# A change to a kernel

A Trainium2 kernel in raw Bass. Each change is traced through the code before it is run; then its result is given, and at the end why.

## The inputs

From the reference program:

~~~python
kernel_name = 'mk_prb_d1_jaxref_r8_603534'
_drawn_inputs = setup_inputs
def setup_inputs(seed: int=0):
    np.random.seed(seed)
    _w = jnp.asarray
    def _L0_attn_setup():
        import jax, jax.numpy as jnp
        import numpy as np
        N_HEAD = 16
        MIN_CTX = 32
        FULL_CTX = 128
        def _pruning_ratio(T):
            if T < MIN_CTX:
                return 1.0
            if T >= FULL_CTX:
                return 0.2
            progress = (T - MIN_CTX) / (FULL_CTX - MIN_CTX)
            return 0.5 - 0.3 * progress
        key = jax.random.key(seed)
        ks = jax.random.split(key, 3)
        B, T, C = (2, 256, 128)
        x = jax.random.normal(ks[0], (B, T, C), jnp.float32)
        w_attn = jax.random.normal(ks[1], (3 * C, C), jnp.float32) * 0.02
        b_attn = jnp.zeros((3 * C,), jnp.float32)
        w_proj = jax.random.normal(ks[2], (C, C), jnp.float32) * 0.02
        b_proj = jnp.zeros((C,), jnp.float32)
        return {'x': x, 'w_attn': w_attn, 'b_attn': b_attn, 'w_proj': w_proj, 'b_proj': b_proj}
    _L0_attn_in = _L0_attn_setup()
    def _L0_ffn_setup():
        import jax, jax.numpy as jnp
        import numpy as np
        B, S, D_MODEL, D_FF, E, R, TOP_K = (4, 256, 128, 512, 8, 16, 2)
        key = jax.random.key(seed)
        ks = jax.random.split(key, 9)
        sd = 1.0 / np.sqrt(D_MODEL)
        return {'hidden_states': jax.random.normal(ks[0], (B, S, D_MODEL), jnp.float32), 'wi': jax.random.normal(ks[1], (D_FF, D_MODEL), jnp.float32) * sd, 'bi': jax.random.normal(ks[2], (D_FF,), jnp.float32) * 0.01, 'wo': jax.random.normal(ks[3], (D_MODEL, D_FF), jnp.float32) * (1.0 / np.sqrt(D_FF)), 'bo': jax.random.normal(ks[4], (D_MODEL,), jnp.float32) * 0.01, 'lora_A': jax.random.normal(ks[5], (E, R, D_MODEL), jnp.float32) * sd, 'lora_B': jax.random.normal(ks[6], (E, D_FF, R), jnp.float32) * 0.02, 'gate_w': jax.random.normal(ks[7], (E, D_MODEL), jnp.float32) * sd, 'gate_b': jax.random.normal(ks[8], (E,), jnp.float32) * 0.01}
    _L0_ffn_in = _L0_ffn_setup()
    _d = {'L0_attn_x': _L0_attn_in['x'], 'L0_attn_w_attn': _L0_attn_in['w_attn'], 'L0_attn_b_attn': _L0_attn_in['b_attn'], 'L0_attn_w_proj': _L0_attn_in['w_proj'], 'L0_attn_b_proj': _L0_attn_in['b_proj'], 'L0_ffn_wi': _L0_ffn_in['wi'], 'L0_ffn_bi': _L0_ffn_in['bi'], 'L0_ffn_wo': _L0_ffn_in['wo'], 'L0_ffn_bo': _L0_ffn_in['bo'], 'L0_ffn_lora_A': _L0_ffn_in['lora_A'], 'L0_ffn_lora_B': _L0_ffn_in['lora_B'], 'L0_ffn_gate_w': _L0_ffn_in['gate_w'], 'L0_ffn_gate_b': _L0_ffn_in['gate_b']}
    _x0 = _d['L0_attn_x']
    _d['L0_attn_x'] = jax.random.normal(jax.random.fold_in(jax.random.key(seed), 1), (8, 512, 128), dtype=_x0.dtype)
    del _x0
    return _d
def setup_inputs(seed=0):
    import zlib
    import numpy as np
    out = dict(_drawn_inputs(seed))
    spreads = {'L0_attn_b_attn': (0.0, 0.531), 'L0_attn_b_proj': (0.0, 0.1)}
    factors = {'L0_attn_w_attn': 8.0,
     'L0_attn_w_proj': 3.586,
     'L0_ffn_bi': 8.0,
     'L0_ffn_bo': 6.371,
     'L0_ffn_gate_b': 23.412}
    for name, (base, spread) in spreads.items():
        noise = np.random.default_rng([zlib.crc32(name.encode()), seed]).standard_normal(out[name].shape)
        drawn = base * np.exp(spread * noise) if base else spread * noise
        out[name] = jnp.asarray(drawn.astype(out[name].dtype))
    for name, factor in factors.items():
        out[name] = (out[name] * factor).astype(out[name].dtype)
    return out
~~~

## The kernel

This version passes the check below. Parts that the changes do not touch are left out, as marked.

~~~python
from contextlib import ExitStack
import concourse.bass as bass
from concourse import mybir
F32 = mybir.dt.float32
BF16 = mybir.dt.bfloat16
ALU = mybir.AluOpType
ACT = mybir.ActivationFunctionType
AX = mybir.AxisListType.X
P = 128
B, T, C = 8, 512, 128
XN = 3
NH, HD = 16, 8
NA = T // P
HALF = ((0, 1), (2, 3))
FF, NE, R = 512, 8, 16
NF = FF // P
# ... lines 17 to 26 left out
AIM = KEEP - SLACK / 2 + 0.5
PADS = SLACK
# ... lines 29 to 35 stand in the diff
UNITS = [(a, h, 4 // w) for a, w in ((0, 1), (1, 2), (2, 4), (3, 4)) for h in range(0, NH, 4 // w)]
NU = len(UNITS)
LAST = [max(u for u in range(NU) if UNITS[u][0] == a) for a in range(NA)]
HEADS_TO = [sum(x[2] for x in UNITS[:u + 1]) for u in range(NU)]
OFF = [P * a * (a + 1) // 2 for a in range(NA + 1)]
FOFF = [sum(T - P * x for x in range(c)) for c in range(NA + 1)]
NS_RING, NT_RING, NM_RING = 3, 2, 2
NBANKS = NM_RING + NT_RING + NS_RING + 1
NA_RING, NP_RING = 7, 6
LAG_T, LAG_P = 4, 5
OUT_LAG = 0
TAIL = 13
# ... lines 48 to 53 stand in the diff
def ffn_jobs(z, masks, hidden, downs):
    return [("z", z, "act"), ("mask0", masks[0], "dve"), ("mask1", masks[1], "dve")] + \
        [(f"h{f}{j}", hidden[f] + j, "act") for f in range(NF) for j in range(2)] + \
# ... lines 57 to 64 stand in the diff
    "moments": 0, "root": 0, "norm": 1, "xt": 2, "q": 4, "k": 14, "rest_q": 4, "second_q": 5, "third_q": 6,
    "rest_k": 14, "second_k": 15, "third_k": 16, "s0": 5, "s1": 6, "s2": 7, "s3": 8, "scan0": 6, "scan1": 7,
# ... lines 67 to 70 left out
    "replace0_wide": 26, "top1_wide": 26, "replace1_wide": 27, "last": 29, "mask_2": 30, "mask_3": 32,
# ... lines 72 to 101 left out
        self.at, self.number, self.bank, self.before, self.reads = {}, {}, {}, {}, {}
        self.last = {}
# ... lines 104 to 133 left out
def build(nc, x, w_attn, b_attn, w_proj, b_proj, wi, bi, wo, bo, lora_a, lora_b, gate_w, gate_b, out):
    ctx = ExitStack()
    with ctx:
        def sb(name, shape, dt=F32):
            return ctx.enter_context(nc.sbuf_tensor(name, shape, dt))
        def sem(name):
            return ctx.enter_context(nc.semaphore(name))
        ident = sb("ident", [P, P])
# ... lines 142 to 157 left out
        raw_bi = raw[0:NF, 2304:2432]
        raw_bias = raw[0:3, 2432:2560]
# ... lines 160 to 166 stand in the diff
        wv = sb("wv", [C, P + NE])
        wi_t = sb("wi_t", [C, FF])
        wo_t = sb("wo_t", [P, NF, C])
        b_t = sb("b_t", [NE * R, FF])
        a_t = sb("a_t", [C, NE * R])
        wp_t = sb("wp_t", [P, C])
# ... lines 173 to 175 left out
        v_row = sb("v_row", [1, C])
# ... lines 177 to 185 left out
        xn = sb("xn", [P, NA, C])
        xnt = sb("xnt", [C, 2, T])
        qk32 = sb("qk32", [P, 2, T])
        parts = sb("parts", [P, 2, 3, T], BF16)
# ... lines 190 to 200 stand in the diff
        above = sb("above", [P, NA])
        step_to = sb("step_to", [P, NA])
# ... lines 203 to 227 left out
        z = sb("z", [P, T])
        zm = sb("zm", [P, 2, T])
# ... lines 230 to 241 stand in the diff
        res = sb("res", [P, NA, C])
        head0 = [tile[0:HD, :, :].rearrange("d a c -> d (a c)") for tile in (res, down)]
        def bank(name):
            return ctx.enter_context(nc.psum_tensor(name, [P, 512], F32))
        ps_s = [bank(f"ps_s{i}") for i in range(NS_RING)]
        ps_t = [bank(f"ps_t{i}") for i in range(NT_RING)]
        ps_o = bank("ps_o")
        ps_m = [bank(f"ps_m{i}") for i in range(NM_RING)]
        banks = ps_m + ps_t + [ps_o] + ps_s
# ... lines 251 to 259 left out
        weighed, summed, taken = s["weighed"], s["summed"], s["taken"]
        m_full, act_read, dve_read = s["m_full"], s["act_read"], s["dve_read"]
        varred, rooted, xn_done, topped, halved, split, stacked = s["varred"], s["rooted"], s["xn_done"], s["topped"], s["halved"], s["split"], s["stacked"]
        less_done, exp_done, hot_wide = s["less_done"], s["exp_done"], s["hot_wide"]
        scanned, nf_done, selected, mask_done = s["scanned"], s["nf_done"], s["selected"], s["mask_done"]
# ... lines 265 to 272 left out
        def run_block():
            plan = Plan()
            def into(m):
                return m % 2
            at = plan.slot
# ... lines 278 to 280 left out
            def wait_full(eng, name, k):
                eng.wait_ge(m_full, full(name, k))
            def wait_read(eng, name, k):
                who, n = plan.reads[name, k]
                eng.wait_ge(act_read if who == "act" else dve_read, n)
            def groups_to(u):
                return NG * (u // NU) + GROUP_OF[u % NU] + 1
            def m_bank(name, k):
                return banks[plan.bank[name, k]]
# ... lines 290 to 296 stand in the diff
                def _(sp):
                    def fetch(m):
# ... lines 299 to 304 left out
                    def make_stacks(m):
# ... lines 306 to 309 left out
                        for lo, hi, done in ((0, 2 * P, halved), (2 * P, T, stacked)) if m == 0 else ((0, T, stacked),):
                            for t in range(2):
                                sp.wait_ge(split, 2 * m + t + 1)
                                stack, part = ((qs, Q_PART), (ks, K_PART))[t]
                                for j in range(len(part)):
                                    sp.dma_start(stack[8 * j:8 * j + 8, into(m), :, lo:hi],
                                                 parts[:, t, part[j], lo:hi]).then_inc(done, 16)
                    def make_first_heads(m):
                        wait_full(sp, "s3", m - 1)
                        for t in range(2):
                            sp.wait_ge(split, 2 * m + t + 1)
                            part = (Q_PART, K_PART)[t]
# ... lines 322 to 343 left out
                    for j in range(2):
                        sp.dma_start(bias_rows[0:3, j, :, :], bias_part[:, j, :, :, :]).then_inc(w_rows, 16)
# ... lines 346 to 362 left out
                def _(pool):
                    chain = [0]
                    def link(ins):
                        chain[0] += 1
                        ins.then_inc(pool_chain, 1)
                        pool.wait_ge(pool_chain, chain[0])
# ... lines 369 to 376 left out
                    link(nc.gpsimd.memset(ident16[:, :], 0.0))
                    link(nc.gpsimd.affine_select(out=ident16[:, :], in_=ident16[:, :], compare_op=ALU.not_equal,
                                                 fill=1.0, base=0, pattern=[[-1, P]], channel_multiplier=1))
                    link(nc.gpsimd.memset(causal[:, :], 0.0))
                    link(nc.gpsimd.affine_select(out=causal[:, :], in_=causal[:, :], compare_op=ALU.is_ge,
                                                 fill=-BIG, base=0, pattern=[[-1, P]], channel_multiplier=1))
                    link(nc.gpsimd.iota(query[:, :], pattern=[[P, NA]], base=1, channel_multiplier=1,
                                        allow_small_or_imprecise_dtypes=True))
                    link(nc.gpsimd.iota(pad_no[:, :, :], pattern=[[0, NA], [1, PADS]], base=KEEP - SLACK, channel_multiplier=0,
# ... lines 386 to 391 stand in the diff
                            for stack in (qs, ks):
                                nc.gpsimd.memset(stack[:, 1].rearrange("p h t -> p (h t)").bitcast(F32), 0.0)\
                                    .then_inc(zeroed_1, 1)
                        if t == at("root", n):
# ... lines 396 to 408 left out
                            nc.gpsimd.tensor_tensor(shift[:, :], minus_mean[:, :], rstd[:, :], ALU.mult).then_inc(centred, 1)
                        for j in range(2):
                            if t == at(("rest_q", "rest_k")[j], n):
# ... lines 412 to 416 left out
                            if t == at(("third_q", "third_k")[j], n):
                                pool.wait_ge(parted, 2 * n + j + 1)
                                nc.gpsimd.tensor_tensor(parts[:, j, 2, :], rest[:, j, :], parts[:, j, 1, :],
                                                        ALU.subtract).then_inc(split, 1)
# ... lines 421 to 427 stand in the diff
                                wait_read(pool, f"f{a}", n)
                                edge = nf[:, OFF[a] + P * a:OFF[a + 1]]
                                nc.gpsimd.tensor_tensor(edge, edge, causal[:, :], ALU.add).then_inc(nf_done, 1)
                            if t != at(f"mask_{a}", n):
                                continue
                            pool.wait_ge(limited, NA * n + a + 1)
                            edge = work[:, a, PADS + P * a:PADS + P * a + P]
                            link(nc.gpsimd.affine_select(out=edge, in_=edge, compare_op=ALU.not_equal, fill=0.0,
                                                         base=0, pattern=[[-1, P]], channel_multiplier=1))
                            if n >= 2:
                                pool.wait_ge(masked, NH * NA * (n - 1))
                            nc.gpsimd.tensor_tensor(mask[:, into(n), OFF[a]:OFF[a + 1]], nf[:, OFF[a]:OFF[a + 1]],
                                                    work[:, a, PADS:PADS + P * (a + 1)], ALU.subtract)\
                                .then_inc(mask_done, 1)
                    for t in range(-AHEAD, end):
                        k, o = divmod(t, NU)
                        if 0 <= k < B:
                            a, h0, g = UNITS[o]
                            w = P * (a + 1)
                            for j in range(g):
                                col = ar[:, t % NA_RING, w * j:w * j + w]
                                pool.wait_ge(masked, NH * NA * k + HEADS_TO[o] - g + j + 1)
# ... lines 450 to 453 left out
                        if 0 <= k < B:
                            for f in range(NF):
                                if o == dict((n, q) for n, q, _ in (FFN_JOBS if k else FIRST_FFN))[f"h{f}1"] + 1:
# ... lines 457 to 462 left out
                                    nc.gpsimd.tensor_tensor(hsum[:, f, :], h[:, 2 * (f % 2), :], h[:, 2 * (f % 2) + 1, :],
                                                            ALU.add).then_inc(h_sum, 1)
                @block.scalar
                def _(act):
                    chain = [0]
                    def link(ins):
                        chain[0] += 1
                        ins.then_inc(act_chain, 1)
                    def copy(dst, src, name, k, last=True, **kw):
                        ins = nc.scalar.activation(dst, src, ACT.Identity, **kw)
                        ins.then_inc(act_read if last else act_chain, 1)
# ... lines 474 to 500 left out
                    def act_prepares(n, t):
# ... lines 502 to 528 left out
                        r, odd = divmod(t - at("search", n), 2)
                        if 0 <= r < ROUNDS_IN and not odd:
                            act.wait_ge(cut_set, (ROUNDS_IN + 1) * n + r + 1)
                            if r == 0:
                                act.wait_ge(nf_done, NA * (n + 1))
                                if n >= 1:
                                    act.wait_ge(mask_done, NA * n)
# ... lines 536 to 540 left out
                    nc.scalar.activation(bqk_dh[:, :].rearrange("t (d h) -> t d h", d=HD),
                                         raw_bias[0:2, :].rearrange("t (h d) -> t d h", d=HD), ACT.Identity).then_inc(b_ready, 1)
                    for t in range(-AHEAD, end):
                        k, o = divmod(t, NU)
                        for name, n in plan.at.get(t, []):
# ... lines 546 to 561 left out
                            elif name in ("q", "k"):
# ... lines 563 to 571 left out
                                copy(qk32[:, j, :], m[:, :], name, n, False, bias=bqk_col[:, j:j + 1],
                                     scale=(SCALE, 1.0)[j])
                                copy(parts[:, j, 0, :], m[:, :], name, n, bias=bqk_col[:, j:j + 1],
                                     scale=(SCALE, 1.0)[j])
# ... lines 576 to 586 stand in the diff
                                    act.wait_ge(less_done, n)
                                if n >= 2:
                                    act.wait_ge(summed, NG * (n - 1))
# ... lines 590 to 597 stand in the diff
                                    wait_read(act, "mask1", n - 1)
                                copy(z[:, :], m[:, :], name, n)
                            elif name[0] == "h":
# ... lines 601 to 604 left out
                                    wait_read(act, "small", 0)
                                nc.scalar.activation(h[:, 2 * (f % 2) + j, :], m[:, :], ACT.Relu, bias=bi_col[:, f:f + 1])\
# ... lines 607 to 615 stand in the diff
                            act.wait_ge(turned, u + 1)
                            if u >= NP_RING:
                                act.wait_ge(summed, groups_to(u - NP_RING))
                            w = P * (a + 1) * g
                            nc.scalar.activation(pr[:, u % NP_RING, 0:w], ps_t[u % NT_RING][:, 0:w], ACT.Exp, scale=-1.0)\
                                .then_inc(weighed, 1)
                        for kk in range(B):
# ... lines 623 to 631 stand in the diff
                def _(pe):
                    def fill(name, n):
# ... lines 634 to 636 left out
                        c = into(n)
                        if name == "w_attn":
# ... lines 639 to 645 left out
                            last = nc.tensor.transpose(m[:, 388:391], raw_bias[:, :], ident[0:3, 0:3])
                        elif name == "w_in":
                            pe.wait_ge(w_in, 16 * NW)
                            for f in range(NF):
                                last = nc.tensor.transpose(m[:, P * f:P * f + P], raw_wi[:, f, :], ident[:, :])
                        elif name == "w_out":
                            pe.wait_ge(w_in, 16 * NW)
                            for f in range(NF):
                                last = nc.tensor.transpose(m[:, P * f:P * f + P], raw_wo[:, P * f:P * f + P], ident[:, :])
                        elif name == "lora_b":
                            pe.wait_ge(w_in, 16 * NW)
                            for f in range(NF):
                                last = nc.tensor.transpose(m[:, P * f:P * f + P],
                                                           raw_b[:, f].rearrange("p e r -> p (e r)"), ident[:, :])
                        elif name == "small":
# ... lines 661 to 664 left out
                            last = nc.tensor.transpose(m[:, 264:268], raw_bi[:, :], ident[0:NF, 0:NF])
                        elif name == "rows":
# ... lines 667 to 670 left out
                            last = nc.tensor.matmul(m[0:1, P:2 * P], bv_col[:, :], wp_t[:, :], start=True, stop=True)
                        elif name == "xt":
                            pe.wait_ge(xn_done, NA * (n + 1))
                            for a in range(NA):
                                last = nc.tensor.transpose(m[:, P * a:P * a + P], xn[:, a, :], ident[:, :])
                        elif name in ("q0", "k0"):
# ... lines 677 to 679 left out
                            last = nc.tensor.matmul(m[0:HD, :], heads[:, :, 0], xnt[:, c, :], start=True, stop=True)
# ... lines 681 to 686 left out
                        elif name in ("v0", "v1"):
# ... lines 688 to 690 left out
                            for a in HALF[int(name[1])]:
                                at = (P + NE) * (a % 2)
                                last = nc.tensor.matmul(m[:, at:at + P + NE], xnt[:, c, P * a:P * a + P], wv[:, :],
                                                        start=True, stop=True)
                        elif name[0] == "s":
                            j = int(name[1])
                            if n <= 1:
                                wait_read(pe, "k0", n)
                                last = nc.tensor.matmul(m[:, 0:T - P * j], head0[1][:, P * j:P * j + P],
                                                        head0[0][:, P * j:T], start=True, stop=True)
                            else:
                                pe.wait_ge(topped, 192 * (n - 1))
                                last = nc.tensor.matmul(m[:, 0:T - P * j], first_heads[:, 1, P * j:P * j + P],
                                                        first_heads[:, 0, P * j:T], start=True, stop=True)
                        elif name == "flag":
                            pe.wait_ge(sel, n + 1)
                            last = nc.tensor.matmul(m[0:1, 0:NA], ones[:, 0:1], bad[:, :], start=True, stop=True)
                        elif name[0] == "f":
                            a = int(name[1])
                            pe.wait_ge(scanned, NA * n + a + 1)
                            for j in range(a + 1):
                                at = FOFF[j] + P * (a - j)
                                last = nc.tensor.transpose(m[:, P * j:P * j + P], ft[:, at:at + P], ident[:, :])
                        elif name == "z":
                            if n == 0:
                                wait_read(pe, "small", 0)
                            last = nc.tensor.matmul(m[:, :], a_t[:, :], xnt[:, n % 2, :], start=True, stop=True)
                        elif name[0:4] == "mask":
# ... lines 719 to 722 left out
                            for a in range(NA):
                                last = nc.tensor.matmul(m[:, P * a:P * a + P], hot_x[:, n % 2, j, a, :], ident16[:, :],
                                                        start=True, stop=True)
                        elif name[0] == "h":
# ... lines 727 to 734 left out
                            last = nc.tensor.matmul(m[:, :], b_t[:, P * f:P * f + P], zm[:, j, :], start=False, stop=True,
                                                    skip_group_check=(j == 1))
                        elif name[0:4] == "down":
                            pe.wait_ge(h_sum, NF * (n + 1))
                            if n == 0:
                                wait_read(pe, "w_out", 0)
# ... lines 741 to 766 stand in the diff
                        last.then_inc(m_full, 1)
                    def wait_early(bank):
                        for i, one in enumerate(banks):
                            if one is bank and i in plan.last:
                                wait_read(pe, *plan.last[i])
                    def score(u):
                        k, o = divmod(u, NU)
                        a, h0, g = UNITS[o]
# ... lines 775 to 779 left out
                        if u < NS_RING:
                            wait_early(ps_s[u])
                        else:
# ... lines 783 to 790 stand in the diff
                        a, h0, g = UNITS[o]
                        pe.wait_ge(shifted, NH * NA * k + HEADS_TO[o])
# ... lines 793 to 796 left out
                        for j in range(g * (a + 1)):
                            last = nc.tensor.transpose(ps_t[u % NT_RING][:, P * j:P * j + P],
                                                       ar[:, u % NA_RING, P * j:P * j + P], ident[:, :])
                        last.then_inc(turned, 1)
                    def weigh(u):
                        k, o = divmod(u, NU)
# ... lines 803 to 822 stand in the diff
                            score(t)
                        if 0 <= t - LAG_T < NU * B:
                            turn(t - LAG_T)
                        for name, n in plan.at.get(t, []):
# ... lines 827 to 829 left out
                @block.vector
                def _(dve):
                    chain = [0]
                    mark = {}
                    def link(ins):
                        chain[0] += 1
                        ins.then_inc(dve_chain, 1)
                        dve.wait_ge(dve_chain, chain[0])
                    def constants():
                        nc.vector.memset(ones[:, :], 1.0).then_inc(w_prep, 1)
                        nc.vector.memset(ks[:, 0].rearrange("p h t -> p (h t)").bitcast(F32), 0.0).then_inc(zeroed, 1)
# ... lines 841 to 848 left out
                        for a in range(NA):
                            link(nc.vector.memset(ft[:, FOFF[a]:FOFF[a] + 1], 0.0))
                            link(nc.vector.memset(row_len[:, a:a + 1], float(P * (a + 1))))
                            link(nc.vector.memset(damp[:, a:a + 1], (1.0 - PART) / (1 if a < 2 else 2)))
                    def bias_parts():
                        dve.wait_ge(w_small, 16 * NW_SMALL)
                        wait_read(dve, "rows", 0)
                        link(nc.vector.tensor_tensor(bias2[:, 0, :], bias2[:, 0, :], v_row[:, :], ALU.add))
                        link(nc.vector.tensor_scalar(bias2[:, 1, :], bias2[:, 1, :], 2.0, None, ALU.mult))
                        for part in range(3):
                            link(nc.vector.tensor_copy(bias_part[:, :, part, 0, :], bias2[:, :, :]))
                            if part < 2:
# ... lines 861 to 867 stand in the diff
                        if i == 0:
                            dve.wait_ge(x_in, 16 * (n + 1))
# ... lines 870 to 881 left out
                    def route_step(n, i):
                        if i < 0:
# ... lines 884 to 888 left out
                            nc.vector.tensor_tensor(logit[:, :, :], no_bias[:, :, :],
                                                    gate_rows[:, :].rearrange("p (o e) -> p o e", o=1)
                                                    .to_broadcast([P, NA, NE]), ALU.add).then_inc(dve_chain, 1)
# ... lines 892 to 898 left out
                        elif i == 1:
                            ins = nc.vector.tensor_tensor(less[:, :, 0:NE], logit[:, :, :], wide(best[:, 0, :]), ALU.subtract)
                        elif i == 2:
                            ins = nc.vector.scalar_tensor_tensor(out=tie[:, :, :], in0=less[:, :, 0:NE], scalar=0.0,
# ... lines 903 to 908 left out
                        elif i == 5:
                            ins = nc.vector.scalar_tensor_tensor(out=logit[:, :, :], in0=hot[:, 0], scalar=-BIG,
# ... lines 911 to 913 left out
                        elif i == 7:
                            ins = nc.vector.tensor_tensor(eq[:, :, :], logit[:, :, :],
                                                          less[:, :, NE:NE + 1].to_broadcast([P, NA, NE]), ALU.is_equal)
                        elif i == 8:
                            ins = nc.vector.tensor_tensor(tie[:, :, :], eq[:, :, :], rank[:, :, :], ALU.mult)
# ... lines 919 to 924 left out
                    def share_step(n, i):
# ... lines 926 to 932 left out
                        else:
                            dve.wait_ge(dve_chain, mark["share"])
                            ins = nc.vector.scalar_tensor_tensor(
                                out=vsum[:, c, :], in0=expd[:, :, NE:NE + 1].rearrange("p a o -> p (a o)"), scalar=1.0,
                                in1=den[:, :], op0=ALU.add, op1=ALU.mult)
# ... lines 938 to 940 left out
                    def forget(n, j):
                        if j == 0 and n >= 1:
                            wait_full(dve, f"f{NA - 1}", n - 1)
# ... lines 944 to 950 stand in the diff
                        nc.vector.tensor_tensor(cut[:, :], greatest[:, :], reach[:, :], ALU.mult).then_inc(cut_set, 1)
                    def search_count(n, r):
                        dve.wait_ge(cut_set, (ROUNDS_IN + 1) * n + r + 1)
                        if r == 0:
                            dve.wait_ge(nf_done, NA * (n + 1))
                            if n >= 1:
                                dve.wait_ge(mask_done, NA * n)
# ... lines 958 to 964 left out
                    def search_step(n, r, i):
                        if i == 0:
                            dve.wait_ge(dve_chain, mark["search"])
                            dve.wait_ge(counted, 2 * ROUNDS_IN * n + 2 * (r + 1))
                            ins = nc.vector.tensor_tensor(step_to[:, :], row_len[:, :], above[:, :], ALU.subtract)
# ... lines 970 to 972 left out
                        elif i == 2:
                            dve.wait_ge(dve_chain, mark["search"])
                            if r < 2:
                                nc.vector.scalar_tensor_tensor(out=cut[:, :], in0=step_to[:, :], scalar=AIM, in1=cut[:, :],
                                                               op0=ALU.mult, op1=ALU.mult).then_inc(cut_set, 1)
                                return
                            ins = nc.vector.scalar_tensor_tensor(out=step_to[:, :], in0=step_to[:, :], scalar=PART * AIM,
                                                                 in1=damp[:, :], op0=ALU.mult, op1=ALU.add)
                        else:
                            dve.wait_ge(dve_chain, mark["search"])
                            nc.vector.tensor_tensor(cut[:, :], cut[:, :], step_to[:, :], ALU.mult).then_inc(cut_set, 1)
# ... lines 984 to 1082 left out
                    nc.vector.memset(qs[:, 0].rearrange("p h t -> p (h t)").bitcast(F32), 0.0).then_inc(zeroed, 1)
                    for t in range(-AHEAD, end):
                        k, o = divmod(t, NU)
                        for name, n in plan.at.get(t, []):
# ... lines 1087 to 1091 left out
                            elif name[0] == "f":
                                a = int(name[1])
                                wait_full(dve, name, n)
                                if n >= 1 and a == 0:
                                    dve.wait_ge(mask_done, NA * n)
# ... lines 1097 to 1099 left out
                            elif name[0:4] == "mask":
# ... lines 1101 to 1106 left out
                                nc.vector.tensor_tensor(zm[:, j, :], m[:, :], z[:, :], ALU.mult).then_inc(dve_read, 1)
                            elif name[0:4] == "down":
                                wait_full(dve, name, n)
                                for a in HALF[int(name[4])]:
                                    ins = nc.vector.scalar_tensor_tensor(
                                        out=down[:, a, :], in0=m[:, P * a:P * a + P], scalar=vsum[:, n % 2, a:a + 1],
                                        in1=xs[:, n % XN, a, :], op0=ALU.mult, op1=ALU.add)
                                ins.then_inc(dve_read, 1)
                            elif name[0:2] == "ot":
                                a = int(name[2])
# ... lines 1117 to 1131 stand in the diff
                                    dve.wait_ge(stored, 32 * n)
                                nc.vector.tensor_tensor(res[:, lo:hi, :].rearrange("p a c -> p (a c)"),
                                                        m[:, 0:P * (hi - lo)],
                                                        down[:, lo:hi, :].rearrange("p a c -> p (a c)"), ALU.add)\
                                    .then_inc(dve_read, 1)
                        small_steps(t, 0)
                        if 0 <= k < B:
                            a, h0, g = UNITS[o]
# ... lines 1140 to 1143 left out
                            if h0 == 0:
                                dve.wait_ge(mask_done, NA * k + a + 1)
                            if g == NH // QUAD:
                                heads = ar[:, t % NA_RING, :].rearrange("p (h t) -> p h t", h=g)
                                chain[0] += 1
                                nc.vector.tensor_tensor(
                                    heads, ps_s[t % NS_RING][:, :].rearrange("p (h t) -> p h t", h=g),
                                    mask[:, k % 2, OFF[a]:OFF[a + 1]].rearrange("p (o t) -> p o t", o=1)
                                    .to_broadcast([P, g, w]), ALU.add).then_inc(dve_chain, 1)
# ... lines 1153 to 1168 left out
                        for n in range(B):
# ... lines 1170 to 1176 left out
                            r, odd = divmod(t - at("search", n), 2)
# ... lines 1178 to 1217 left out
~~~

## The check

Each version is built for the chip and then run in the instruction-level simulator with its race detector on. The run must end, and the outputs must be finite and agree with the reference within bounds. A version can fail by a data race, a semaphore race, a deadlock, NaN or inf, wrong values, a read of memory that it has not written, or a refusal by the build. The simulator fills memory that was never written with NaN and refuses most reads of bytes that still belong to an earlier tile.

## Change 1, to the kernel above

~~~diff
--- before.py
+++ after.py
@@ -29,7 +29,10 @@
 ROUNDS = -(-KEEP // 8)
 WIDE = PADS + T
 VW = HD + 1
-OW = 512 // NH
+OW = 32
+HALF_OW = OW // 2
+PAIR = 41
+OUT_COLS = HALF_OW * NH
 Q_PART = (0, 0, 1, 1, 0, 2)
 K_PART = (0, 1, 0, 1, 2, 0)
 ROWS = 96
@@ -48,6 +51,7 @@
 QUAD = 4
 GROUPS = NH // QUAD
 GROUP_OF = [GROUPS * a + h // QUAD for a, h, g in UNITS]
+ORDER = [8 * (i // 8) + 2 * (i % 4) + i % 8 // 4 for i in range(NH)]
 ENDS_GROUP = [u + 1 == NU or GROUP_OF[u + 1] != GROUP_OF[u] for u in range(NU)]
 PLACE_OF = {(a, h + j): (u, (a + 1) * j) for u, (a, h, g) in enumerate(UNITS) for j in range(g)}
 NG = NA * GROUPS
@@ -57,8 +61,8 @@
         [("down0", downs[0], "dve"), ("down1", downs[1], "dve")]
 FIRST_FFN = ffn_jobs(6, (17, 19), (22, 24, 27, 30), (34, 36))
 FFN_JOBS = ffn_jobs(4, (8, 8), (15, 18, 21, 23), (29, 31))
-OT_AT, YT_AT, PROJ_AT = (12, 19, 36, 50), (17, 22, 39, 52), (40, 55)
-ATT_JOBS = [(f"ot{a}", OT_AT[a], "dve") for a in range(NA)] + [(f"yt{a}", YT_AT[a], "act") for a in range(NA)] + \
+OT_AT, YT_AT, PROJ_AT = (19, 50), (22, 52), (40, 55)
+ATT_JOBS = [(f"ot{a}", OT_AT[a], "dve") for a in range(2)] + [(f"yt{a}", YT_AT[a], "act") for a in range(2)] + \
     [("proj0", PROJ_AT[0], "dve"), ("proj1", PROJ_AT[1], "dve")]
 AHEAD = 26
 FIRST_AT = {
@@ -160,7 +164,7 @@
         bqk_dh = raw[0:2, 2560:2688]
         gate_row = sb("gate_row", [1, NE])
         bias2 = sb("bias2", [1, 2, C])
-        bias_rows = sb("bias_rows", [ROWS, 2, NA - 1, C], BF16)
+        bias_rows = sb("bias_rows", [ROWS, 2, 2, C], BF16)
         ones16 = sb("ones16", [ROWS, P], BF16)
         wq = sb("wq", [C, P])
         wk = sb("wk", [C, P])
@@ -190,11 +194,14 @@
         qs = sb("qs", [ROWS, 2, NH, T], BF16)
         ks = sb("ks", [ROWS, 2, NH, T], BF16)
         first_heads = sb("first_heads", [ROWS, 2, T], BF16)
-        va = sb("va", [P, 2, NA, (NH - 1) * VW + OW])
-        s0 = sb("s0", [P, FOFF[NA]])
+        va = sb("va", [P, 2, NA, NH // 2 * PAIR + VW])
         ft = sb("ft", [P, FOFF[NA]])
         nf = sb("nf", [P, OFF[NA]])
         work = sb("work", [P, NA, WIDE])
+        s0_place = ((0, 0), (1, 0), (2, 0), (1, 3 * P))
+        def s0(j, lo, hi):
+            row, at = s0_place[j]
+            return work[:, row, at + lo:at + hi]
         greatest = sb("greatest", [P, NA])
         damp = sb("damp", [P, NA])
         cut = sb("cut", [P, NA])
@@ -230,12 +237,12 @@
         rest = zm
         h = sb("h", [P, 4, T])
         hsum = sb("hsum", [P, NF, T])
-        bias_part = hsum[0:1, 0:3, :].rearrange("o f t -> o (f t)").bitcast(BF16)[:, 0:6 * (NA - 1) * C]\
-            .rearrange("o (j q a c) -> o j q a c", j=2, q=3, a=NA - 1)
+        bias_part = hsum[0:1, 0:3, :].rearrange("o f t -> o (f t)").bitcast(BF16)[:, 0:12 * C]\
+            .rearrange("o (j q a c) -> o j q a c", j=2, q=3, a=2)
         down = sb("down", [P, NA, C])
         mx = sb("mx", [P, NA_RING, 4])
         pr = sb("pr", [P, NP_RING, T])
-        rec = sb("rec", [P, NH])
+        rec = sb("rec", [P, 2 * NH])
         out_t = sb("out_t", [P, T])
         y = sb("y", [P, NA, NH, HD])
         yt = sb("yt", [P, NA, P])
@@ -290,7 +297,7 @@
             with nc.Block() as block:
                 def store(sp, k, part):
                     wait_read(sp, ("proj0", "proj1")[part], k)
-                    lo, hi = ((0, NA - 1), (NA - 1, NA))[part]
+                    lo, hi = ((0, 2), (2, NA))[part]
                     sp.dma_start(out_d[bass.ds(k, 1), :, lo:hi, :].rearrange("o p a c -> p (o a) c"),
                                  res[:, lo:hi, :]).then_inc(stored, 16)
                 @block.sync
@@ -386,6 +393,8 @@
                                         allow_small_or_imprecise_dtypes=True))
                     link(nc.gpsimd.memset(first_heads[:, :, :].rearrange("p t c -> p (t c)").bitcast(F32), 0.0))
                     link(nc.gpsimd.memset(va[:, :, :, :], 1.0))
+                    for p in range(NH // 2):
+                        link(nc.gpsimd.memset(va[:, :, :, PAIR * p + HALF_OW:PAIR * p + HALF_OW + VW], 0.0))
                     nc.gpsimd.memset(half_mark[:, :], -MARK / 2).then_inc(const, 1)
                     def pool_prepares(n, t):
                         if n == 1 and t == at("root", 0):
@@ -421,7 +430,7 @@
                         for a in range(NA):
                             if t == at(f"s{a}", n):
                                 wait_read(pool, f"s{a}", n)
-                                edge = s0[:, FOFF[a]:FOFF[a] + P]
+                                edge = s0(a, 0, P)
                                 nc.gpsimd.affine_select(out=edge, in_=edge, compare_op=ALU.is_gt, fill=0.0, base=0,
                                                         pattern=[[1, P]], channel_multiplier=-1).then_inc(ruled, 1)
                             if t == at(f"f{a}", n):
@@ -576,11 +585,11 @@
                             elif name[0] == "s":
                                 j = int(name[1])
                                 if n >= 1:
-                                    act.wait_ge(scanned, NA * (n - 1) + j + 1)
+                                    act.wait_ge(mask_done, NA * (n - 1) + s0_place[j][0] + 1)
                                 else:
                                     act.wait_ge(const, 2)
                                 w = T - P * j
-                                nc.scalar.activation(s0[:, FOFF[j]:FOFF[j] + w], m[:, 0:w], ACT.Relu,
+                                nc.scalar.activation(s0(j, 0, w), m[:, 0:w], ACT.Relu,
                                                      scale=not_first[:, min(j, 1):min(j, 1) + 1]).then_inc(act_read, 1)
                             elif name in ("v0", "v1"):
                                 if n >= 1:
@@ -590,8 +599,12 @@
                                 half = HALF[int(name[1])]
                                 both = slice(half[0], half[-1] + 1)
                                 m3 = m[:, 0:2 * (P + NE)].rearrange("p (a w) -> p a w", a=2)
-                                copy(va[:, into(n), both, 0:NH * VW].rearrange("p a (h d) -> p a h d", d=VW)[:, :, :, 0:HD],
-                                     m3[:, :, 0:P].rearrange("p a (h d) -> p a h d", d=HD), name, n, False)
+                                for i, a in enumerate(half):
+                                    for s in range(2):
+                                        copy(va[:, into(n), a, 0:NH // 2 * PAIR]
+                                             .rearrange("p (h d) -> p h d", d=PAIR)[:, :, OW * s:OW * s + HD],
+                                             m3[:, i, 0:P].rearrange("p (h s d) -> p h s d", s=2, d=HD)[:, :, s, :],
+                                             name, n, False)
                                 copy(no_bias[:, both, :], m3[:, :, P:P + NE], name, n)
                             elif name == "z":
                                 if n >= 1:
@@ -607,9 +620,9 @@
                                     .then_inc(act_read, 1)
                             elif name[0:2] == "yt":
                                 a = int(name[2])
-                                if n >= 1 and a in (0, 3):
-                                    wait_full(act, ("proj0", "proj1")[a == 3], n - 1)
-                                copy(yt[:, a, :], m[:, 0:P], name, n)
+                                if n >= 1:
+                                    wait_full(act, f"proj{a}", n - 1)
+                                copy(yt[:, 2 * a:2 * a + 2, :].rearrange("p a t -> p (a t)"), m[:, 0:2 * P], name, n)
                         u = t - LAG_T
                         if 0 <= u < NU * B:
                             a, h0, g = UNITS[u % NU]
@@ -623,9 +636,13 @@
                             for a in range(NA):
                                 if t == NU * kk + LAST[a] + LAG_P + OUT_LAG:
                                     act.wait_ge(summed, NG * kk + GROUPS * (a + 1))
-                                    if NA * kk + a >= 1:
-                                        wait_full(act, f"ot{(a + 3) % NA}", kk - (a < 1))
-                                    nc.scalar.activation(out_t[:, :], ps_o[:, :], ACT.Identity).then_inc(taken, 1)
+                                    if kk >= 1:
+                                        wait_full(act, f"ot{a // 2}", kk - 1)
+                                    cols = OUT_COLS * (a % 2)
+                                    if a >= 2:
+                                        wait_full(act, "ot0", kk)
+                                    nc.scalar.activation(out_t[:, cols:cols + OUT_COLS], ps_o[:, cols:cols + OUT_COLS],
+                                                         ACT.Identity).then_inc(taken, 1)
                         for n in range(B):
                             act_prepares(n, t)
                 @block.tensor
@@ -741,26 +758,28 @@
                                 pe.wait_ge(w_rows, 32)
                             lo, hi = HALF[int(name[4])][0], HALF[int(name[4])][-1] + 1
                             nc.tensor.matmul(m[:, P * lo:P * hi], ones16[:, :],
-                                             bias_rows[:, 1, 0:hi - lo, :].rearrange("p a c -> p (a c)"), start=True, stop=False)
+                                             bias_rows[:, 1, :, :].rearrange("p a c -> p (a c)"), start=True, stop=False)
                             for a in range(lo, hi):
                                 for f in range(NF):
                                     last = nc.tensor.matmul(m[:, P * a:P * a + P], hsum[:, f, P * a:P * a + P],
                                                             wo_t[:, f, :], start=False, stop=(a == hi - 1 and f == NF - 1))
                         elif name[0:2] == "ot":
                             a = int(name[2])
-                            pe.wait_ge(taken, NA * n + a + 1)
-                            for c in range(GROUPS):
+                            pe.wait_ge(taken, NA * n + 2 * a + 2)
+                            for c in range(4):
                                 last = nc.tensor.transpose(m[:, P * c:P * c + P], out_t[:, P * c:P * c + P],
                                                            ident[:, :])
                         elif name[0:2] == "yt":
                             a = int(name[2])
                             wait_read(pe, f"ot{a}", n)
-                            last = nc.tensor.transpose(m[:, 0:P], y[:, a, :, :].rearrange("p h d -> p (h d)"), ident[:, :])
+                            for i in range(2):
+                                last = nc.tensor.transpose(m[:, P * i:P * i + P],
+                                                           y[:, 2 * a + i, :, :].rearrange("p h d -> p (h d)"), ident[:, :])
                         elif name[0:4] == "proj":
-                            lo, hi = ((0, NA - 1), (NA - 1, NA))[int(name[4])]
-                            wait_read(pe, f"yt{hi - 1}", n)
+                            lo, hi = ((0, 2), (2, NA))[int(name[4])]
+                            wait_read(pe, f"yt{lo // 2}", n)
                             nc.tensor.matmul(m[:, 0:P * (hi - lo)], ones16[:, :],
-                                             bias_rows[:, 0, 0:hi - lo, :].rearrange("p a c -> p (a c)"), start=True, stop=False)
+                                             bias_rows[:, 0, :, :].rearrange("p a c -> p (a c)"), start=True, stop=False)
                             for a in range(lo, hi):
                                 last = nc.tensor.matmul(m[:, P * (a - lo):P * (a - lo) + P], yt[:, a, :], wp_t[:, :],
                                                         start=False, stop=(a == hi - 1))
@@ -783,8 +802,8 @@
                             kk, oo = divmod(u - NS_RING, NU)
                             pe.wait_ge(masked, NH * NA * kk + HEADS_TO[oo])
                         for j in range(g):
-                            last = nc.tensor.matmul(ps_s[u % NS_RING][:, w * j:w * j + w], qs[:, k % 2, h0 + j, P * a:P * a + P],
-                                                    ks[:, k % 2, h0 + j, 0:w], start=True, stop=True)
+                            last = nc.tensor.matmul(ps_s[u % NS_RING][:, w * j:w * j + w], qs[:, k % 2, ORDER[h0 + j], P * a:P * a + P],
+                                                    ks[:, k % 2, ORDER[h0 + j], 0:w], start=True, stop=True)
                         last.then_inc(scored, 1)
                     def turn(u):
                         k, o = divmod(u, NU)
@@ -803,20 +822,23 @@
                         a, h0, g = UNITS[o]
                         group = GROUP_OF[o] % GROUPS
                         pe.wait_ge(weighed, u + 1)
-                        if group == 0 and NA * k + a >= 1:
-                            pe.wait_ge(taken, NA * k + a)
-                        elif group == 0:
+                        if group == 0 and NA * k + a >= 2:
+                            pe.wait_ge(taken, NA * k + a - 1)
+                        elif group == 0 and a == 0:
                             wait_early(ps_o)
                             wait_read(pe, "v1", 0)
+                        block, odd = divmod(group, 2)
+                        col = OUT_COLS * (a % 2) + P * block
                         for c in range(a + 1):
                             for j in range(QUAD):
                                 hh = QUAD * group + j
                                 unit, at = PLACE_OF[a, hh]
                                 at = P * (at + c)
-                                last = nc.tensor.matmul(ps_o[OW * j:OW * j + OW, P * group:P * group + P],
-                                                        va[:, k % 2, c, VW * hh:VW * hh + OW],
+                                from_v = PAIR * (ORDER[hh] // 2) + HALF_OW * odd
+                                last = nc.tensor.matmul(ps_o[OW * j:OW * j + OW, col:col + P],
+                                                        va[:, k % 2, c, from_v:from_v + OW],
                                                         pr[:, (NU * k + unit) % NP_RING, at:at + P],
-                                                        start=(c == 0), stop=(c == a))
+                                                        start=(c == 0 and odd == 0), stop=(c == a and odd == 1))
                         last.then_inc(summed, 1)
                     for t in range(-AHEAD, end):
                         if 0 <= t < NU * B:
@@ -861,7 +883,7 @@
                                 link(nc.vector.tensor_tensor(bias2[:, :, :], bias2[:, :, :], bias_part[:, :, part, 0, :],
                                                              ALU.subtract))
                         link(nc.vector.memset(bias_rows[:, :, :, :], 0.0))
-                        for a in range(1, NA - 1):
+                        for a in range(1, 2):
                             link(nc.vector.tensor_copy(bias_part[:, :, :, a, :], bias_part[:, :, :, 0, :]))
                         nc.vector.memset(ones16[:, :], 1.0).then_inc(w_prep, 1)
                     def moments_step(n, i):
@@ -944,7 +966,7 @@
                         w = T - P * j
                         dve.wait_ge(ruled, NA * n + j + 1)
                         nc.vector.tensor_tensor_scan(ft[:, FOFF[j] + 1:FOFF[j] + w], ones[:, 0:w - 1],
-                                                     s0[:, FOFF[j]:FOFF[j] + w - 1], 0.0, ALU.mult, ALU.add)\
+                                                     s0(j, 0, w - 1), 0.0, ALU.mult, ALU.add)\
                             .then_inc(scanned, 1)
                     def search_start(n):
                         dve.wait_ge(dve_read, plan.reads[f"f{NA - 1}", n][1])
@@ -1117,15 +1139,15 @@
                                 wait_full(dve, name, n)
                                 if n >= 1:
                                     wait_full(dve, f"yt{a}", n - 1)
-                                o3 = m[:, :].rearrange("p (h d) -> p h d", d=OW)
-                                link(nc.vector.reciprocal(rec[:, :].rearrange("p (h o) -> p h o", o=1),
-                                                          o3[:, :, HD:VW]))
+                                o4 = m[:, :].rearrange("p (g d) -> p g d", d=HALF_OW)
+                                link(nc.vector.reciprocal(rec[:, :].rearrange("p (g o) -> p g o", o=1),
+                                                          o4[:, :, HD:VW]))
                                 nc.vector.tensor_tensor(
-                                    y[:, a, :, :], o3[:, :, 0:HD],
-                                    rec[:, :].rearrange("p (h o) -> p h o", o=1).to_broadcast([P, NH, HD]), ALU.mult)\
+                                    y[:, 2 * a:2 * a + 2, :, :].rearrange("p a h d -> p (a h) d"), o4[:, :, 0:HD],
+                                    rec[:, :].rearrange("p (g o) -> p g o", o=1).to_broadcast([P, 2 * NH, HD]), ALU.mult)\
                                     .then_inc(dve_read, 1)
                             elif name[0:4] == "proj":
-                                lo, hi = ((0, NA - 1), (NA - 1, NA))[int(name[4])]
+                                lo, hi = ((0, 2), (2, NA))[int(name[4])]
                                 wait_full(dve, name, n)
                                 wait_read(dve, "down1", n)
                                 if n >= 1:
~~~

### Trace

1. The diff, in its order.
- Constants: `OW` stays 32; new `HALF_OW`=16, `PAIR`=41, `OUT_COLS`=256, and `ORDER`, a head permutation.
- Jobs: `ot`/`yt` drop from four to two per batch, at 19/50 and 22/52.
- `bias_rows`, `bias_part`: 3 column blocks become 2.
- `va`: 337 columns. `s0` leaves its own tile and becomes views of `work`. `rec`: 32 columns.
- Stores and `proj` split 2+2.
- Pool: zeroes parts of `va`; `affine_select` works through the `s0` views.
- ACT: `s` waits on `mask_done`; `v` copies use a new layout; `yt` copies two blocks; the `ps_o` read takes half the columns.
- PE: `ot`, `yt`, `proj`, `down`, score heads and `weigh` change; the `taken` wait is looser.
- DVE: bias loop, scan source, `ot` arithmetic.

2. `va` layout. Pair p holds head 2p at 41p..41p+7 with a one at 41p+8, zeros at 41p+16..24, head 2p+1 at 41p+32..39, and a one at 41p+40. The even window 41p..41p+31 gives output rows 0..8 the even head and rows 16..24 zeros. The odd window 41p+16..41p+47 gives rows 0..8 zeros and rows 16..24 the odd head. For p=7 the odd window ends at 287+48=335, inside 337. Columns 328..334 hold the memset's ones. Every byte read is written.

3. Head order. `ORDER` is 0,2,4,6,1,3,5,7, then 8,10,12,14,9,11,13,15. Group 0 holds even heads in quadrants j=0..3; group 1 holds their odd partners, with `odd`=1 and the same `col`. After the transpose, head 8·block+2j+s sits at column 128·block+32j+16s, which is 16·head. `o4` with d=16 reads 32 (row block, head) entries in that order. `y[:, 2*a:2*a+2]` receives them correctly.

4. Accumulation flags. Group 0 starts at c=0; group 1 neither starts nor intervenes with another start, and stops at c=a. The Trainium skill's PSUM page says a start clears the bits of the whole bank in the written quadrant. The next start in quadrant j is group 2's, after group 1 is finished. Other halves hold completed sums, whose data a start leaves alone. The arithmetic closes.

5. `s0` inside `work`. Row 0 holds 512 columns; row 1 holds 384 for j=1 and 128 for j=3 at 384..511; row 2 holds 256. These are disjoint. Before overwriting, ACT waits for `mask_done` of the row, incremented after Pool's last shown read of it. `nf` for this batch follows the scans, so search writes come after. Refilling of the pads per batch is in omitted lines; the printed lines show no fault.

6. Bias and output shapes. `bias_part` takes 12·128=1536 bf16, half of the old 2304-and-less space in `hsum`. `bias_rows[:, 1, :, :]` gives 256 columns, matching `hi - lo`=2 for both halves. `proj` and the store both use (0,2),(2,4). They agree.

7. `out_t` reuse. Take 0/1 waits for the previous batch's `ot0`, take 2/3 for its `ot1`. `ot0` waits `taken` 4n+2, and `ot1` 4n+4. LAST is (3,11,27,43), so ACT takes stand at offsets 8, 16, 32, 48; `ot0` at 19 and `ot1` at 50 follow them. No wait cycle appears.

8. `ps_o` remains one bank, `bank("ps_o")`, with two column halves. The old wait was `taken` ≥ 4k+a; the new one is `pe.wait_ge(taken, NA * k + a - 1)`, covering only the take of two row blocks ago. Question: can PE write one half while ACT reads the other half? The PSUM page says TensorE writing and ScalarE reading one bank and quadrant together is a collision even at disjoint columns, and the hardware does not arbitrate.

9. Inside a batch, other waits can stand in. For a=1, group 0 ends at unit 5 and waits `weighed` ≥ 6. ACT issues exp 5 at t=9, after take 0 at t=8. ACT is strict FIFO, so that exp follows the take. For a=2, group 0 ends at unit 15, whose exp is at t=19, after take 1 at t=16. For a=3, it ends at unit 31, exp at t=35, after take 2 at t=32. All three are ordered.

10. Batch boundary, k=1, a=0. Units of a=0 carry four heads, so group 0 is unit 44 alone. `weigh(44)` waits `weighed` ≥ 45 and `taken` ≥ 4+0-1=3. ACT at t=48 issues exp 44 first, since `u = t - LAG_T`; only afterwards, in the same iteration, the a=3 take of batch 0. Thus `weighed`=45 can arrive before that take runs, and `taken`=3 stands since take 2. The take waits `summed` ≥ 16, from unit 43. It then reads columns 256..511 on all partitions. PE may go on to unit 44 and write columns 0..127 in all four quadrants of the same bank.

11. Can another wait order these two? `ot1` waits `taken` ≥ 4 on PE, but its offset is 50, while `weigh(44)` falls at about 44+`LAG_P`=49. The printed `turn` waits concern `shifted`. Batch 1's `z` at t=48 is read by ACT before the take, as jobs precede exp. `score` waits on `masked`, which DVE and earlier steps drive. Some waits are in omitted lines, but no printed one reaches the a=3 take. This recurs at every batch boundary.

12. Weighing. Indices, shapes, values and slot counts hold. The remaining finding is the unordered TensorE write and ScalarE read of `ps_o` at the batch boundary: bytes are disjoint, the bank and quadrants are shared. The forecast is a PSUM bank conflict reported as a data race, with doubt only over whether the detector judges by bank or by bytes.

Verdict before the run: it fails with a data race (chance of passing: 35 in 100).

### Result

The version failed with a data race.

~~~text
PsumBankConflict: PSUM bank conflict (core 0): PE WRITE(ps_o) and the earlier Activation READ(ps_o) both use PSUM bank 5, partitions 0-31, and nothing orders them: the earlier instruction is Activation instruction #170 and engine PE is only synchronized with Activation instructions through #169.
Prior Instruction I-2313 : ACT Activation wait:S[m_full]>=41 out=[dt.float32@out_t_set+256:[[512, 128], [1, 256]]] in=[dt.float32@ps_o_set+256:[[512, 128], [1, 256]], 0, 1, 0] func=ActivationFunctionType.Identity  update:S[taken]++1
Current Instruction I-4864 :  PE Matmult wait:S[taken]>=3 out=[dt.float32@ps_o_set:[[512, 32], [1, 128]]] in=[dt.float32@pr_set+1024:[[3072, 128], [1, 128]], dt.float32@va_set+1348:[[2696, 128], [1, 32]]] start_tensor_calc=True stop_tensor_calc=False tile_size=(128, 32) tile_position=(0, 0) 
~~~

## Trying a fix

Steps 8 to 10 found it. Activation READ I-2313 is batch 0's last take (`ps_o_set+256`); PE WRITE I-4864 is `weigh(44)`, with `taken`>=3 from `NA * k + a - 1`. Count 3 omits that take. One bank needs every earlier take, so `NA * k + a`, in-batch too.

~~~diff
--- before.py
+++ after.py
@@ -823,7 +823,7 @@
                         group = GROUP_OF[o] % GROUPS
                         pe.wait_ge(weighed, u + 1)
-                        if group == 0 and NA * k + a >= 2:
-                            pe.wait_ge(taken, NA * k + a - 1)
-                        elif group == 0 and a == 0:
+                        if group == 0 and NA * k + a >= 1:
+                            pe.wait_ge(taken, NA * k + a)
+                        elif group == 0:
                             wait_early(ps_o)
                             wait_read(pe, "v1", 0)
~~~

Each row block's first write to `ps_o` now follows all earlier takes. At the boundary `weigh(44)` at t=49 needs the take at t=48, which needs `summed` 16 from unit 43 and an `ot0` issued long before, so no cycle appears. Inside a batch the takes at 8, 16 and 32 precede weighs at 10, 20 and 36. The packed heads, merged jobs and `s0` views stay. The risk is a later fault, such as `work` pads or `out_t` reuse, hidden behind this stop. Chance of passing: 85 in 100.

The patched version passed the check.

The run confirms that waiting for `NA * k + a` takes removes the conflict; the patched version was not run on a chip. The patch cures the fault. It gives up PE's run ahead of a take into the other column half; inside a batch the exps already gave that order. In `out_t`, take 0 waits by name for the previous `ot0`, though `ot1` read those bytes last. The take's own wait on `summed` also orders it after that read: PE runs `ot1` at t=50, before unit 47's `weigh` at t=52, which supplies the count.

## Why change 1 failed

The deciding rule is bank by quadrant, not columns, as the Trainium skill's PSUM page has it. Before the change `pe.wait_ge(taken, NA * k + a)` made group 0 of each row block wait for the previous block's read of `ps_o`.

A chip would be harmed if the two overlap: that page measures this pairing, TensorE write against ScalarE read, as a `PSUM_COLLISION`, mostly with wrong data read.

The trace in hindsight. Step 10 decided it, with the exp of unit 44 issued ahead of the a=3 take.

Step 6 says "half of the old 2304-and-less space", which is false; the old slice was 6·3·128=2304, so 1536 is two thirds of it.

Step 9 recounts correctly: the exps at t=9, 19 and 35 follow the takes at t=8, 16 and 32.

Step 11 rested partly on left-out waits; the message settles that none orders the pair. Step 12's doubt, bank or bytes, is settled: the checker judges by bank and partitions. Step 5 left the refilling of the pads to omitted lines; the patched version leaves that code unchanged and passes.

To carry over. When one PSUM bank is split into column halves so that a TensorE write may run ahead of a ScalarE read of the other half, check the order by bank and quadrant. Work the loosened wait at the batch boundary, where the engine's issue order no longer supplies it.
